# A change to a kernel

A Trainium2 kernel in Tile for eight cores. Each change is traced through the code before it is run; then its result is given, and at the end why.

## The inputs

From the reference program:

~~~python
kernel_name = 'mk_conv_preact_d2_conv_nhwc256_836ebb'
~~~

The reference program's inputs, by name, type and shape, before any split over the cores:

~~~text
x: bfloat16 [1, 128, 256, 256]
L0_conv_nonbatched_bias: bfloat16 [1, 8, 256, 256]
L0_conv_Wq: bfloat16 [256, 256]
L0_conv_Wk: bfloat16 [256, 256]
L0_conv_Wv: bfloat16 [256, 256]
L0_conv_Wg: bfloat16 [256, 256]
L0_conv_gating_bias: bfloat16 [256]
L0_conv_Wo: bfloat16 [256, 256]
L0_conv_bo: bfloat16 [256]
L1_conv_mask: bfloat16 [1, 128, 256]
L1_conv_nonbatched_bias: bfloat16 [1, 8, 256, 256]
L1_conv_w_qkv: bfloat16 [768, 256]
L1_conv_w_gate: bfloat16 [256, 256]
L1_conv_gating_bias: bfloat16 [256]
L1_conv_w_o: bfloat16 [256, 256]
L1_conv_b_o: bfloat16 [256]
~~~

## The kernel

This version passes the check below.

~~~python
import numpy as np
import concourse.libnrt as ln
from concourse import mybir
from concourse.kernels.custom_comms.operand import get_peer_info
BF = mybir.dt.bfloat16
F32 = mybir.dt.float32
AF = mybir.ActivationFunctionType
OP = mybir.AluOpType
AX = mybir.AxisListType
GROUPS = [list(range(8))]
SCALE = 32.0 ** -0.5
NROW = 16
NPAIR = 8
LAG = 4
N_IT = 8 * NPAIR
POOL_SLOTS = (1, 3, 5, 7)
LOGICAL = {a.logical: a for a in (ln.ArmIdentity(k, n=128) for k in range(128))}
def input_shard_spec():
    return {
        "x": (None, ("core_a", "core_b", "hbm"), None, None),
        "L1_conv_mask": (None, ("core_a", "core_b", "hbm"), None),
    }
def col(ap_1d, tile_, nc, eng):
    eng.dma_start(out=tile_, in_=ap_1d.rearrange("(k p) -> p k", p=128))
def kernel(tc, ins, outs):
    nc = tc.nc
    x = ins["x"]
    out = outs[0]
    const = tc.sbuf_pool(name="const", bufs=1)
    cp = const.__enter__()
    work_cm = tc.sbuf_pool(name="work", bufs=2)
    wk = work_cm.__enter__()
    ident = cp.tile([128, 128], BF, name="ident")
    grp = cp.tile([128, 128], F32, name="grp")
    ones_bf = cp.tile([128, 1], BF, name="ones_bf")
    nc.scalar.dma_start(out=ident[:], in_=nc.inline_tensor(np.eye(128, dtype=mybir.dt.np(BF)), name="c_ident")[:, :])
    g = np.kron(np.eye(16), np.ones((8, 8))).astype(np.float32) / (8.0 * 128 * 256)
    nc.scalar.dma_start(out=grp[:], in_=nc.inline_tensor(g, name="c_grp")[:, :])
    nc.vector.memset(ones_bf[:], 1.0)
    x1T = cp.tile([128, 2, NROW * 256], BF, name="x1T")
    expB1 = cp.tile([128, 8, 2, 256], BF, name="expB1")
    W1 = cp.tile([128, 5, 2, 256], BF, name="W1")
    em = cp.tile([128, 2, NROW], F32, name="em")
    bo_b = cp.tile([128, 256], BF, name="bo_b")
    vecs = cp.tile([128, 3, 2], BF, name="vecs")
    gbh = cp.tile([128, 2, 2], F32, name="gbh")
    rec0 = cp.tile([128, NROW * 2, 2, 4], F32, name="rec0")
    rec1 = cp.tile([128, NROW * 2, 2, 4], F32, name="rec1")
    st1 = cp.tile([128, 2, 2, NPAIR], F32, name="st1")
    bmax = cp.tile([128, 2, 4], F32, name="bmax")
    nrm = cp.tile([128, 2, 4], F32, name="nrm")
    l0_cm = tc.sbuf_pool(name="l0", bufs=1)
    lp = l0_cm.__enter__()
    xT = lp.tile([128, 2, NROW * 256], BF, name="xT")
    expB0 = lp.tile([128, 8, 2, 256], BF, name="expB0")
    W0 = lp.tile([128, 5, 2, 256], BF, name="W0")
    st_cm = tc.sbuf_pool(name="st", bufs=1)
    sp = st_cm.__enter__()
    x_nat = sp.tile([128, NROW, 2, 256], BF, name="x_nat")
    wn = sp.tile([128, 2, 5, 2, 256], BF, name="wn")
    bn = sp.tile([128, 2, 8, 2, 256], BF, name="bn")
    mk = sp.tile([NROW, 256], BF, name="mk")
    mke = sp.tile([NROW, 256], BF, name="mke")
    sst = sp.tile([128, 4], F32, name="sst")
    scr = sp.tile([128, 128], F32, name="scr")
    for a, b in ((0, 4), (4, 8), (8, 12), (12, 15), (15, 16)):
        nc.sync.dma_start(out=x_nat[:, a:b], in_=x[0, a:b].rearrange("r (p t) c -> p r t c", t=2))
    wsrc = [
        [ins["L0_conv_Wq"][:, :], ins["L0_conv_Wk"][:, :], ins["L0_conv_Wv"][:, :], ins["L0_conv_Wg"][:, :], ins["L0_conv_Wo"][:, :]],
        [
            ins["L1_conv_w_qkv"][0:256, :],
            ins["L1_conv_w_qkv"][256:512, :],
            ins["L1_conv_w_qkv"][512:768, :],
            ins["L1_conv_w_gate"][:, :],
            ins["L1_conv_w_o"][:, :],
        ],
    ]
    bsrc = [ins["L0_conv_nonbatched_bias"], ins["L1_conv_nonbatched_bias"]]
    def load_w(l):
        return [nc.sync.dma_start(out=wn[:, l, j], in_=wsrc[l][j].rearrange("(b p) c -> p b c", p=128)) for j in range(5)]
    def load_b(l):
        return [
            nc.sync.dma_start(out=bn[:, l, h : h + 4], in_=bsrc[l][0, h : h + 4].rearrange("h (p t) k -> p h t k", t=2))
            for h in range(0, 8, 4)
        ]
    load_w(0)
    bo0 = cp.tile([128, 2], F32, name="bo0")
    psS_cm = tc.psum_pool(name="psS", bufs=2)
    psS = psS_cm.__enter__()
    psP_cm = tc.psum_pool(name="psP", bufs=3)
    psP = psP_cm.__enter__()
    psV_cm = tc.psum_pool(name="psV", bufs=1)
    psV = psV_cm.__enter__()
    ms_cm = tc.manual_schedule(engines={mybir.EngineType.PE, mybir.EngineType.Activation, mybir.EngineType.DVE})
    ms_cm.__enter__()
    zero = cp.tile([128, 512], BF, name="zero")
    nc.vector.memset(zero[:], 0.0)
    warm = psS.tile([128, 2, 2, 256], F32, name="S")
    for w in range(8):
        nc.tensor.matmul(warm[:, 0].rearrange("p a b -> p (a b)"), zero[:, 0:128], zero[:], start=True, stop=True)
    gram2 = psS.tile([128, 2, 2, 256], F32, name="S")
    sums2 = psS.tile([128, 2, 2, 256], F32, name="S")
    gram = [gram2[:, b].rearrange("p a b -> p (a b)") for b in range(2)]
    sums = [sums2[:, b].rearrange("p a b -> p (a b)") for b in range(2)]
    def ppt():
        return psP.tile([128, 512], F32, name="pp")
    def evac(eng, dst, src, scale=None):
        if eng == 0:
            nc.vector.tensor_copy(dst, src) if scale is None else nc.vector.tensor_scalar(dst, src, scale, None, OP.mult)
        else:
            nc.scalar.activation(dst, src, AF.Copy, scale=1.0 if scale is None else scale)
    def x_transposes(p, eng):
        tv = ppt()[:].bitcast(BF).rearrange("p (b c) -> p b c", b=2)
        for b in range(2):
            for i in range(4):
                nc.tensor.transpose(tv[:, b, i * 128 : i * 128 + 128], x_nat[:, 2 * p + i // 2, i % 2, b * 128 : b * 128 + 128], ident[:])
        evac(eng, xT[:, :, p * 512 : p * 512 + 512], tv)
    def prep_w(l, W, j, eng):
        n = min(2, 5 - j)
        tv = ppt()[:].bitcast(BF).rearrange("p (j k e) -> p j k e", j=2, k=2)
        for jj in range(n):
            for k in range(2):
                for b in range(2):
                    nc.tensor.transpose(tv[:, jj, k, b * 128 : b * 128 + 128], wn[:, l, j + jj, b, k * 128 : k * 128 + 128], ident[:])
        evac(eng, W[:, j : j + n], tv[:, 0:n], scale=0.5 if j == 4 else None)
    def prep_b(l, E, h):
        tv = ppt()[:].bitcast(BF).rearrange("p (h k q) -> p h k q", h=2, k=2)
        for hh in range(2):
            for kt in range(2):
                for qt in range(2):
                    nc.tensor.transpose(tv[:, hh, kt, qt * 128 : qt * 128 + 128], bn[:, l, h + hh, qt, kt::2], ident[:])
        nc.scalar.activation(E[:, h : h + 2], tv, AF.Exp)
    def bias_abs(l, hb):
        nc.vector.tensor_reduce(
            bmax[:, l, hb : hb + 1],
            bn[:, l, 2 * hb : 2 * hb + 2].rearrange("p h t k -> p (h t k)"),
            AX.X,
            OP.max,
            apply_absolute_value=True,
        )
    for t in range(2 * NROW):
        for b in range(2):
            blk = x_nat[:, t // 2, t % 2, b * 128 : b * 128 + 128]
            nc.tensor.matmul(gram[b][:, 0:128], blk, blk, start=(t == 0), stop=(t == 31))
            nc.tensor.matmul(sums[b][:, 0:1], blk, ones_bf[:], start=(t == 0), stop=(t == 31))
    for b in range(2):
        nc.vector.tensor_copy(sst[:, b : b + 1], sums[b][:, 0:1])
        pay_last = nc.vector.scalar_tensor_tensor(scr[:], gram[b][:, 0:128], 1.0, ident[:], OP.mult, OP.mult, accum_out=sst[:, 2 + b : 3 + b])
    late = load_b(0)
    with nc.allow_non_contiguous_dma("small vectors"):
        for i, nm in enumerate(("L0_conv_gating_bias", "L0_conv_bo", "L1_conv_gating_bias")):
            late.append(nc.sync.dma_start(out=vecs[:, i], in_=ins[nm][:].rearrange("(k p) -> p k", p=128)))
    late.append(nc.sync.dma_start(out=bo_b[:], in_=ins["L1_conv_b_o"][:].unsqueeze(0).to_broadcast([128, 256])))
    late.append(nc.sync.dma_start(out=mk[:], in_=ins["L1_conv_mask"][0]))
    late += load_w(1) + load_b(1)
    for d in late:
        tc.add_manual_dep(
            d.ins, pay_last.ins.name, mybir.DependencyInfo(mybir.DependencyClass.Sync, mybir.DependencyReason.DATA), reason="load order"
        )
    def gather(l, payload):
        allst = cp.tile([128, 8, 4], F32, name=f"allst{l}")
        with tc.collective(replica_groups=GROUPS, shared_outs=[allst[:]], sems=1) as cc:
            cc.remote_dma_broadcast_einops(allst[:], payload, remote_sem=cc.sems[0], repeat="R p f -> S p R f")
            cc.wait_inc(cc.sems[0], 16, acquire=[allst[:]])
        return allst
    def stats(l, allst):
        tot = wk.tile([128, 4], F32, name="tot")
        nc.vector.tensor_reduce(tot[:], allst[:].rearrange("p r f -> p f r"), AX.X, OP.add)
        pt = ppt()
        nc.tensor.matmul(pt[:, 0:4], grp[:], tot[:], start=True, stop=True)
        mv = wk.tile([128, 4], F32, name="mv")
        nc.vector.tensor_copy(mv[:], pt[:, 0:4])
        var = wk.tile([128, 2], F32, name="var")
        nc.vector.tensor_tensor(var[:], mv[:, 0:2], mv[:, 0:2], OP.mult)
        nc.vector.tensor_tensor(var[:], mv[:, 2:4], var[:], OP.subtract)
        nc.vector.tensor_scalar(var[:], var[:], 0.0, 1e-5, OP.max, OP.add)
        nc.gpsimd.tensor_tensor(nrm[:, l, 0:2], var[:], half[:], OP.pow)
        nc.vector.scalar_tensor_tensor(nrm[:, l, 2:4], mv[:, 0:2], -1.0, nrm[:, l, 0:2], OP.mult, OP.mult)
    half = cp.tile([128, 2], F32, name="half")
    nc.gpsimd.memset(half[:], -0.5)
    allst0 = gather(0, sst[:])
    prep_w(0, W0, 0, 1)
    x_transposes(0, 0)
    prep_w(0, W0, 2, 1)
    x_transposes(1, 0)
    prep_w(0, W0, 4, 1)
    stats(0, allst0)
    prep_b(0, expB0, 0)
    def vec_prep():
        nc.vector.tensor_scalar(gbh[:, 0], vecs[:, 0], 0.5, None, OP.mult)
        nc.vector.tensor_scalar(gbh[:, 1], vecs[:, 2], 0.5, None, OP.mult)
        nc.vector.tensor_copy(bo0[:], vecs[:, 1])
    def mask_prep():
        m1 = sp.tile([NROW, 256], F32, name="m1")
        nc.vector.tensor_scalar(m1[:], mk[:], -1.0, 1e9, OP.add, OP.mult)
        nc.scalar.activation(mke[:], m1[:], AF.Exp)
        t = ppt()[:].bitcast(BF)
        for kt in range(2):
            nc.tensor.transpose(t[:, kt * 16 : kt * 16 + 16], mke[:, kt::2], ident[0:16, 0:16])
        nc.vector.tensor_copy(em[:].rearrange("p k r -> p (k r)"), t[:, 0:32])
    def make_layer(l, src, W, E, rec, finish_pair, extra):
        st = {}
        def get(p):
            return st.setdefault(p, {})
        def xn(p):
            d = get(p)
            d["xn"] = wk.tile([128, 2, 512], BF, name="xn")
            eng = nc.vector if p == 0 else nc.gpsimd
            for k in range(2):
                eng.tensor_scalar(
                    d["xn"][:, k], src[:, k, 512 * p : 512 * p + 512], nrm[:, l, k : k + 1], nrm[:, l, 2 + k : 3 + k], OP.mult, OP.add
                )
        def proj_T(p, j, name, b):
            d = get(p)
            if b == 0:
                d[name] = wk.tile([128, 2, 512], BF, name=name)
            t = ppt()
            for k in range(2):
                nc.tensor.matmul(t[:], W[:, j, k, b * 128 : b * 128 + 128], d["xn"][:, k], start=(k == 0), stop=(k == 1))
            if j == 3:
                nc.scalar.activation(d[name][:, b], t[:], AF.Tanh, bias=gbh[:, l, b : b + 1], scale=0.5)
            else:
                nc.vector.tensor_copy(d[name][:, b], t[:])
        def proj_V(p, half):
            d = get(p)
            if half == 0:
                d["v"] = wk.tile([128, 4, 8, 33], BF, name="v")
                if l == 0:
                    nc.gpsimd.memset(d["v"][:, :, :, 32:33], 1.0)
                else:
                    for r in range(2):
                        nc.gpsimd.tensor_copy(
                            d["v"][:, 2 * r : 2 * r + 2, :, 32], em[:, :, 2 * p + r].unsqueeze(2).to_broadcast([128, 2, 8])
                        )
            t = ppt()
            for tt in range(2):
                for k in range(2):
                    c0 = half * 256 + tt * 128
                    nc.tensor.matmul(t[:, tt * 256 : tt * 256 + 256], d["xn"][:, k, c0 : c0 + 128], W[:, 2, k], start=(k == 0), stop=(k == 1))
            if l == 0:
                nc.vector.tensor_copy(
                    d["v"][:, 2 * half : 2 * half + 2, :, 0:32], t[:].rearrange("p (t h c) -> p t h c", t=2, h=8)
                )
            else:
                for tt in range(2):
                    nc.vector.tensor_scalar(
                        d["v"][:, 2 * half + tt, :, 0:32],
                        t[:, tt * 256 : tt * 256 + 256].rearrange("p (h c) -> p h c", h=8),
                        em[:, tt, 2 * p + half : 2 * p + half + 1],
                        None,
                        OP.mult,
                    )
        def qk(s):
            p, i = divmod(s, 8)
            row, u = divmod(i, 4)
            hg, half = divmod(u, 2)
            d = get(p)
            S = psS.tile([128, 2, 2, 256], F32, name="S")
            for kt in range(2):
                for hh in range(2):
                    a = 32 * (2 * half + hh)
                    nc.tensor.matmul(
                        S[:, hh, kt],
                        d["k"][a : a + 32, hg, row * 256 + kt * 128 : row * 256 + kt * 128 + 128],
                        d["q"][a : a + 32, hg, row * 256 : row * 256 + 256],
                        start=True,
                        stop=True,
                        tile_position=(a, 0),
                    )
            P = wk.tile([128, 2, 2, 256], BF, name="P", bufs=4)
            nc.scalar.activation(P[:], S[:], AF.Exp, scale=SCALE)
            d[("P", i)] = P
        def mult(s):
            p, i = divmod(s, 8)
            hg, half = divmod(i % 4, 2)
            d = get(p)
            P = d.pop(("P", i))
            PB = wk.tile([128, 2, 2, 256], BF, name="PB", bufs=LAG + 3)
            h0 = hg * 4 + half * 2
            eng = nc.gpsimd if i in POOL_SLOTS and s < 8 * NPAIR - 3 else nc.vector
            eng.tensor_tensor(
                PB[:].rearrange("p a b c -> p (a b c)"),
                P[:].rearrange("p a b c -> p (a b c)"),
                E[:, h0 : h0 + 2].rearrange("p a b c -> p (a b c)"),
                OP.mult,
            )
            d[("PB", i)] = PB
        def pv(s):
            p, i = divmod(s, 8)
            row, u = divmod(i, 4)
            hg, half = divmod(u, 2)
            if half == 0:
                return
            d = get(p)
            d["pv"] = psV.tile([128, 2, 4, 33], F32, name="pv")
            for h4 in range(4):
                PB = d[("PB", i - 1 + h4 // 2)]
                for qt in range(2):
                    for kt in range(2):
                        nc.tensor.matmul(
                            d["pv"][:, qt, h4],
                            PB[:, h4 % 2, kt, qt * 128 : qt * 128 + 128],
                            d["v"][:, 2 * row + kt, hg * 4 + h4],
                            start=(kt == 0),
                            stop=(kt == 1),
                        )
            rc = rec[:, (2 * p + row) * 2 + hg]
            nc.vector.reciprocal(rc, d["pv"][:, :, :, 32])
            if hg == 0:
                d["w"] = wk.tile([128, 2, 256], BF, name="w")
            nc.vector.tensor_tensor(
                d["w"][:, :, hg * 128 : hg * 128 + 128].rearrange("p t (h c) -> p t h c", h=4),
                d["pv"][:, :, :, 0:32],
                rc.unsqueeze(3).to_broadcast([128, 2, 4, 32]),
                OP.mult,
            )
            if hg == 1:
                d[("w", row)] = d["w"]
        def g1(p):
            d = get(p)
            d["g1"] = wk.tile([128, 2, 512], BF, name="g1")
            nc.vector.tensor_scalar(d["g1"][:], d["g"][:], 1.0, None, OP.add)
        def gate(p, row):
            d = get(p)
            w = d.pop(("w", row))
            wT = ppt()[:].bitcast(BF)[:, 0:512].rearrange("p (b q) -> p b q", b=2)
            for b in range(2):
                for qt in range(2):
                    nc.tensor.transpose(wT[:, b, qt * 128 : qt * 128 + 128], w[:, qt, b * 128 : b * 128 + 128], ident[:])
            if row == 0:
                d["gT"] = wk.tile([128, 2, 512], BF, name="gT")
            nc.vector.tensor_tensor(
                d["gT"][:, :, row * 256 : row * 256 + 256], wT, d["g1"][:, :, row * 256 : row * 256 + 256], OP.mult
            )
        def run():
            fill = {}
            def at(s, f):
                fill.setdefault(s, []).append(f)
            N = 8 * NPAIR
            for p in range(NPAIR):
                b = 8 * p
                last = p == NPAIR - 1
                for row in range(2):
                    at(b + 4 * row + 3 + LAG + (1 if last and row else 2), lambda p=p, row=row: gate(p, row))
                for n, f in enumerate(finish_pair(p, get)):
                    at(b + 7 + LAG + (2 + n // 2 if last else 4 + n), f)
                at(b + 6, lambda p=p: g1(p))
            for p in range(NPAIR):
                b = 8 * p
                at(b - 7 if p else -3, lambda p=p: xn(p))
                for n, (name, j, blk) in enumerate((("q", 0, 0), ("k", 1, 0), ("q", 0, 1), ("k", 1, 1))):
                    at(b - 3 + n, lambda p=p, j=j, name=name, blk=blk: proj_T(p, j, name, blk))
                for h in range(2):
                    at(b + 1 + h, lambda p=p, h=h: proj_V(p, h))
                for blk in range(2):
                    at(b + 3 + blk, lambda p=p, blk=blk: proj_T(p, 3, "g", blk))
            for k, f in extra:
                at(k, f)
            for s in range(min(fill), max(max(fill), N + LAG) + 1):
                if 0 <= s < N:
                    qk(s)
                if 0 <= s - 1 < N:
                    mult(s - 1)
                for f in fill.get(s, []):
                    f()
                if 0 <= s - LAG < N:
                    pv(s - LAG)
        return run
    def fin0(p, get):
        def piece(b):
            d = get(p)
            t = ppt()
            for k in range(2):
                nc.tensor.matmul(t[:], W0[:, 4, k, b * 128 : b * 128 + 128], d["gT"][:, k], start=(k == 0), stop=(k == 1))
            dst = x1T[:, b, 512 * p : 512 * p + 512]
            nc.vector.scalar_tensor_tensor(
                dst, t[:], bo0[:, b : b + 1], xT[:, b, 512 * p : 512 * p + 512], OP.add, OP.add, accum_out=st1[:, 0, b, p : p + 1]
            )
        def square(b):
            sq = wk.tile([128, 512], BF, name="sq", bufs=1)
            nc.scalar.activation(sq[:], x1T[:, b, 512 * p : 512 * p + 512], AF.Square, accum_out=st1[:, 1, b, p : p + 1])
        return [lambda: piece(0), lambda: piece(1), lambda: square(0), lambda: square(1)]
    extra0 = [(-2, lambda: prep_b(0, expB0, 2)), (-1, vec_prep), (0, lambda: prep_b(0, expB0, 4)), (1, lambda: prep_b(0, expB0, 6))]
    extra0 += [(2 * i, lambda i=i: x_transposes(i + 2, 0)) for i in range(0, 6)]
    extra0 += [(9, mask_prep), (N_IT + 1, lambda: prep_w(1, W1, 0, 1)), (N_IT + 2, lambda: prep_w(1, W1, 2, 1))]
    make_layer(0, xT, W0, expB0, rec0, fin0, extra0)()
    pay1 = wk.tile([128, 4], F32, name="pay1")
    nc.vector.tensor_reduce(pay1[:], st1[:].rearrange("p a b c -> p (a b) c"), AX.X, OP.add)
    allst1 = gather(1, pay1[:])
    prep_w(1, W1, 4, 1)
    prep_b(1, expB1, 0)
    prep_b(1, expB1, 2)
    for l in range(2):
        for hb in range(4):
            bias_abs(l, hb)
    prep_b(1, expB1, 4)
    stats(1, allst1)
    prep_b(1, expB1, 6)
    st_cm.__exit__(None, None, None)
    l0_cm.__exit__(None, None, None)
    rv_cm = tc.sbuf_pool(name="rv", bufs=1)
    rv = rv_cm.__enter__()
    recv = [rv.tile([128, 7, 1024], BF, name=f"recv{i}") for i in range(NPAIR)]
    flag_in = cp.tile([128, 2], F32, name="flag_in")
    flag_all = cp.tile([128, 8, 2], F32, name="flag_all")
    ov = out[0, :, :, :].rearrange("(g r) (p t) c -> p g r t c", r=NROW, t=2)
    with tc.collective(
        replica_groups=GROUPS, shared_outs=[t[:] for t in recv] + [flag_all[:]], sems=NPAIR + 1
    ) as cc:
        def send(i, o):
            for arm in tc.SwitchCoreId([mybir.EngineType.Pool, mybir.EngineType.SP], n=128):
                r = arm.logical % 8
                base = arm.logical - r
                if r != 0:
                    peer = get_peer_info(arm.pa, LOGICAL[base].pa)
                    cc.remote_dma(
                        recv[i][:, r - 1, :],
                        o[:],
                        remote_sem=cc.sems[i],
                        pid=peer.peer_pid,
                        routing_id=peer.peer_routing_id,
                        dma_engine_mask=peer.peer_dma_mask,
                    )
                else:
                    tot = 0
                    for rr in range(1, 8):
                        tot += bin(get_peer_info(LOGICAL[base + rr].pa, arm.pa).peer_dma_mask).count("1")
                    nc.sync.dma_start(
                        out=ov[:, 0, 2 * i : 2 * i + 2].rearrange("p r t c -> p r (t c)"),
                        in_=o[:].rearrange("p (r f) -> p r f", r=2),
                    )
                    cc.wait_inc(cc.sems[i], tot, acquire=[recv[i][:]])
                    for rr in range(2):
                        nc.sync.dma_start(
                            out=ov[:, 1:8, 2 * i + rr].rearrange("p g t c -> p g (t c)"),
                            in_=recv[i][:, :, rr * 512 : rr * 512 + 512],
                        )
        def fin1(p, get):
            def piece(r):
                d = get(p)
                if r == 0:
                    d["o"] = wk.tile([128, 1024], BF, name="o", bufs=3)
                t = ppt()
                for tt in range(2):
                    c0 = r * 256 + tt * 128
                    dst = t[:, tt * 256 : tt * 256 + 256]
                    for k in range(2):
                        nc.tensor.matmul(dst, d["gT"][:, k, c0 : c0 + 128], W1[:, 4, k], start=(k == 0), stop=False, skip_group_check=True)
                    for k in range(2):
                        nc.tensor.matmul(
                            dst[:, k * 128 : k * 128 + 128],
                            x1T[:, k, 512 * p + c0 : 512 * p + c0 + 128],
                            ident[:],
                            start=False,
                            stop=(k == 1),
                            skip_group_check=True,
                        )
                nc.vector.tensor_tensor(
                    d["o"][:, r * 512 : r * 512 + 512].rearrange("p (t c) -> p t c", t=2),
                    t[:].rearrange("p (t c) -> p t c", t=2),
                    bo_b[:].unsqueeze(1).to_broadcast([128, 2, 256]),
                    OP.add,
                )
                if r == 1:
                    send(p, d["o"])
            return [lambda: piece(0), lambda: piece(1)]
        make_layer(1, x1T, W1, expB1, rec1, fin1, [])()
        okc = wk.tile([128, 256], F32, name="okc", bufs=1)
        oks = wk.tile([128, 2], F32, name="oks")
        for l, rec in ((0, rec0), (1, rec1)):
            rf = rec[:].rearrange("p a b c -> p (a b c)")
            nc.vector.tensor_scalar(okc[:], rf, 2.0**40, None, OP.is_le)
            nc.vector.scalar_tensor_tensor(okc[:], rf, 2.0**-60, okc[:], OP.is_ge, OP.mult, accum_out=oks[:, l : l + 1])
        bok = wk.tile([128, 2], F32, name="bok")
        nc.vector.tensor_reduce(bok[:], bmax[:], AX.X, OP.max)
        nc.vector.tensor_scalar(bok[:], bok[:], 40.0, None, OP.is_le)
        nc.vector.tensor_tensor(flag_in[:], oks[:], bok[:], OP.mult)
        cc.remote_dma_broadcast_einops(flag_all[:], flag_in[:], remote_sem=cc.sems[NPAIR], repeat="R p f -> S p R f")
        cc.wait_inc(cc.sems[NPAIR], 16, acquire=[flag_all[:]])
    ms_cm.__exit__(None, None, None)
    rv_cm.__exit__(None, None, None)
    for c in (psV_cm, psP_cm, psS_cm, work_cm, const):
        c.__exit__(None, None, None)
~~~

## The check

Each version is built for the chip and then run in the instruction-level simulator with its race detector on. The run must end, and the outputs must be finite and agree with the reference within bounds. A version can fail by a data race, a semaphore race, a deadlock, NaN or inf, wrong values, a read of memory that it has not written, or a refusal by the build. The simulator fills memory that was never written with NaN and refuses most reads of bytes that still belong to an earlier tile. Tile gives a tile its slot at its first write; tiles of one tag take their slots in the order in which the code first writes them, while other ready work may be reordered; a deadlock over slots is found when the kernel is built.

## Change 1, to the kernel above

~~~diff
--- before.py
+++ after.py
@@ -47,7 +47,7 @@
     rec0 = cp.tile([128, NROW * 2, 2, 4], F32, name="rec0")
     rec1 = cp.tile([128, NROW * 2, 2, 4], F32, name="rec1")
     st1 = cp.tile([128, 2, 2, NPAIR], F32, name="st1")
-    bmax = cp.tile([128, 2, 4], F32, name="bmax")
+    bmax = cp.tile([128, 2], F32, name="bmax")
     nrm = cp.tile([128, 2, 4], F32, name="nrm")
     l0_cm = tc.sbuf_pool(name="l0", bufs=1)
     lp = l0_cm.__enter__()
@@ -115,6 +115,13 @@
             for i in range(4):
                 nc.tensor.transpose(tv[:, b, i * 128 : i * 128 + 128], x_nat[:, 2 * p + i // 2, i % 2, b * 128 : b * 128 + 128], ident[:])
         evac(eng, xT[:, :, p * 512 : p * 512 + 512], tv)
+    def x_transposes2(p, eng):
+        tv = psS.tile([128, 2, 2, 256], F32, name="S")[:].rearrange("p a b c -> p (a b c)").bitcast(BF).rearrange("p (b c) -> p b c", b=2)
+        for b in range(2):
+            for i in range(8):
+                nc.tensor.transpose(tv[:, b, i * 128 : i * 128 + 128], x_nat[:, 2 * p + i // 2, i % 2, b * 128 : b * 128 + 128], ident[:])
+        for b in range(2):
+            evac(eng if b == 0 else 0, xT[:, b, p * 512 : p * 512 + 1024], tv[:, b])
     def prep_w(l, W, j, eng):
         n = min(2, 5 - j)
         tv = ppt()[:].bitcast(BF).rearrange("p (j k e) -> p j k e", j=2, k=2)
@@ -130,14 +137,16 @@
                 for qt in range(2):
                     nc.tensor.transpose(tv[:, hh, kt, qt * 128 : qt * 128 + 128], bn[:, l, h + hh, qt, kt::2], ident[:])
         nc.scalar.activation(E[:, h : h + 2], tv, AF.Exp)
-    def bias_abs(l, hb):
-        nc.vector.tensor_reduce(
-            bmax[:, l, hb : hb + 1],
-            bn[:, l, 2 * hb : 2 * hb + 2].rearrange("p h t k -> p (h t k)"),
-            AX.X,
-            OP.max,
-            apply_absolute_value=True,
-        )
+    babs = {}
+    def bias_abs(l):
+        half_ = bn[:, l].rearrange("p (g h) t k -> p g (h t k)", g=2)
+        m1 = sp.tile([128, 2048], BF, name="bm1")
+        nc.gpsimd.tensor_tensor(m1[:], half_[:, 0], half_[:, 1], OP.abs_max)
+        m2 = sp.tile([128, 1024], BF, name=f"bm2_{l}")
+        nc.gpsimd.tensor_tensor(m2[:], m1[:, 0:1024], m1[:, 1024:2048], OP.abs_max)
+        babs[l] = m2
+    def bias_abs_end(l):
+        nc.vector.tensor_reduce(bmax[:, l : l + 1], babs[l][:], AX.X, OP.max, apply_absolute_value=True)
     for t in range(2 * NROW):
         for b in range(2):
             blk = x_nat[:, t // 2, t % 2, b * 128 : b * 128 + 128]
@@ -168,24 +177,26 @@
         nc.vector.tensor_reduce(tot[:], allst[:].rearrange("p r f -> p f r"), AX.X, OP.add)
         pt = ppt()
         nc.tensor.matmul(pt[:, 0:4], grp[:], tot[:], start=True, stop=True)
-        mv = wk.tile([128, 4], F32, name="mv")
-        nc.vector.tensor_copy(mv[:], pt[:, 0:4])
+        mv = cp.tile([128, 2], F32, name=f"mv{l}")
+        nc.vector.tensor_copy(mv[:], pt[:, 0:2])
+        mvs[l] = mv
         var = wk.tile([128, 2], F32, name="var")
-        nc.vector.tensor_tensor(var[:], mv[:, 0:2], mv[:, 0:2], OP.mult)
-        nc.vector.tensor_tensor(var[:], mv[:, 2:4], var[:], OP.subtract)
-        nc.vector.tensor_scalar(var[:], var[:], 0.0, 1e-5, OP.max, OP.add)
+        nc.vector.scalar_tensor_tensor(var[:], mv[:], -1.0, mv[:], OP.mult, OP.mult)
+        nc.vector.scalar_tensor_tensor(var[:], pt[:, 2:4], 1e-5, var[:], OP.add, OP.add)
         nc.gpsimd.tensor_tensor(nrm[:, l, 0:2], var[:], half[:], OP.pow)
-        nc.vector.scalar_tensor_tensor(nrm[:, l, 2:4], mv[:, 0:2], -1.0, nrm[:, l, 0:2], OP.mult, OP.mult)
+    mvs = {}
     half = cp.tile([128, 2], F32, name="half")
     nc.gpsimd.memset(half[:], -0.5)
     allst0 = gather(0, sst[:])
     prep_w(0, W0, 0, 1)
     x_transposes(0, 0)
     prep_w(0, W0, 2, 1)
-    x_transposes(1, 0)
+    stats(0, allst0)
+    x_transposes(1, 1)
     prep_w(0, W0, 4, 1)
-    stats(0, allst0)
+    x_transposes2(2, 1)
     prep_b(0, expB0, 0)
+    x_transposes2(4, 1)
     def vec_prep():
         nc.vector.tensor_scalar(gbh[:, 0], vecs[:, 0], 0.5, None, OP.mult)
         nc.vector.tensor_scalar(gbh[:, 1], vecs[:, 2], 0.5, None, OP.mult)
@@ -205,9 +216,15 @@
         def xn(p):
             d = get(p)
             d["xn"] = wk.tile([128, 2, 512], BF, name="xn")
-            eng = nc.vector if p == 0 else nc.gpsimd
+            if p == 0:
+                for k in range(2):
+                    nc.vector.tensor_scalar(
+                        d["xn"][:, k], src[:, k, 0:512], mvs[l][:, k : k + 1], nrm[:, l, k : k + 1], OP.subtract, OP.mult
+                    )
+                nc.vector.scalar_tensor_tensor(nrm[:, l, 2:4], mvs[l][:], -1.0, nrm[:, l, 0:2], OP.mult, OP.mult)
+                return
             for k in range(2):
-                eng.tensor_scalar(
+                nc.gpsimd.tensor_scalar(
                     d["xn"][:, k], src[:, k, 512 * p : 512 * p + 512], nrm[:, l, k : k + 1], nrm[:, l, 2 + k : 3 + k], OP.mult, OP.add
                 )
         def proj_T(p, j, name, b):
@@ -277,7 +294,7 @@
             P = d.pop(("P", i))
             PB = wk.tile([128, 2, 2, 256], BF, name="PB", bufs=LAG + 3)
             h0 = hg * 4 + half * 2
-            eng = nc.gpsimd if i in POOL_SLOTS and s < 8 * NPAIR - 3 else nc.vector
+            eng = nc.gpsimd if i in POOL_SLOTS and 4 <= s < 8 * NPAIR - 3 else nc.vector
             eng.tensor_tensor(
                 PB[:].rearrange("p a b c -> p (a b c)"),
                 P[:].rearrange("p a b c -> p (a b c)"),
@@ -349,7 +366,7 @@
                 b = 8 * p
                 at(b - 7 if p else -3, lambda p=p: xn(p))
                 for n, (name, j, blk) in enumerate((("q", 0, 0), ("k", 1, 0), ("q", 0, 1), ("k", 1, 1))):
-                    at(b - 3 + n, lambda p=p, j=j, name=name, blk=blk: proj_T(p, j, name, blk))
+                    at(b - 3 + n + (1 if p == 0 and n >= 2 else 0), lambda p=p, j=j, name=name, blk=blk: proj_T(p, j, name, blk))
                 for h in range(2):
                     at(b + 1 + h, lambda p=p, h=h: proj_V(p, h))
                 for blk in range(2):
@@ -380,9 +397,9 @@
             sq = wk.tile([128, 512], BF, name="sq", bufs=1)
             nc.scalar.activation(sq[:], x1T[:, b, 512 * p : 512 * p + 512], AF.Square, accum_out=st1[:, 1, b, p : p + 1])
         return [lambda: piece(0), lambda: piece(1), lambda: square(0), lambda: square(1)]
-    extra0 = [(-2, lambda: prep_b(0, expB0, 2)), (-1, vec_prep), (0, lambda: prep_b(0, expB0, 4)), (1, lambda: prep_b(0, expB0, 6))]
-    extra0 += [(2 * i, lambda i=i: x_transposes(i + 2, 0)) for i in range(0, 6)]
-    extra0 += [(9, mask_prep), (N_IT + 1, lambda: prep_w(1, W1, 0, 1)), (N_IT + 2, lambda: prep_w(1, W1, 2, 1))]
+    extra0 = [(2, vec_prep), (-1, lambda: bias_abs(0)), (0, lambda: prep_b(0, expB0, 2)), (1, lambda: prep_b(0, expB0, 4)), (2, lambda: prep_b(0, expB0, 6))]
+    extra0 += [(4, lambda: x_transposes(6, 0)), (6, lambda: x_transposes(7, 0))]
+    extra0 += [(9, mask_prep), (N_IT - 2, lambda: bias_abs(1)), (N_IT + 1, lambda: prep_w(1, W1, 0, 1)), (N_IT + 2, lambda: prep_w(1, W1, 2, 1))]
     make_layer(0, xT, W0, expB0, rec0, fin0, extra0)()
     pay1 = wk.tile([128, 4], F32, name="pay1")
     nc.vector.tensor_reduce(pay1[:], st1[:].rearrange("p a b c -> p (a b) c"), AX.X, OP.add)
@@ -390,11 +407,10 @@
     prep_w(1, W1, 4, 1)
     prep_b(1, expB1, 0)
     prep_b(1, expB1, 2)
-    for l in range(2):
-        for hb in range(4):
-            bias_abs(l, hb)
+    bias_abs_end(0)
     prep_b(1, expB1, 4)
     stats(1, allst1)
+    bias_abs_end(1)
     prep_b(1, expB1, 6)
     st_cm.__exit__(None, None, None)
     l0_cm.__exit__(None, None, None)
@@ -472,8 +488,7 @@
             nc.vector.tensor_scalar(okc[:], rf, 2.0**40, None, OP.is_le)
             nc.vector.scalar_tensor_tensor(okc[:], rf, 2.0**-60, okc[:], OP.is_ge, OP.mult, accum_out=oks[:, l : l + 1])
         bok = wk.tile([128, 2], F32, name="bok")
-        nc.vector.tensor_reduce(bok[:], bmax[:], AX.X, OP.max)
-        nc.vector.tensor_scalar(bok[:], bok[:], 40.0, None, OP.is_le)
+        nc.vector.tensor_scalar(bok[:], bmax[:], 40.0, None, OP.is_le)
         nc.vector.tensor_tensor(flag_in[:], oks[:], bok[:], OP.mult)
         cc.remote_dma_broadcast_einops(flag_all[:], flag_in[:], remote_sem=cc.sems[NPAIR], repeat="R p f -> S p R f")
         cc.wait_inc(cc.sems[NPAIR], 16, acquire=[flag_all[:]])
~~~

### Trace

1. The hunks in order.
   - `bmax` shrinks from `[128, 2, 4]` to `[128, 2]`.
   - `x_transposes2` is new: psS tag `S`, 16 transposes, evacuations on two engines.
   - `bias_abs` moves to `nc.gpsimd` with `abs_max`, using sp tiles `bm1`, `bm2_0`, `bm2_1`. `bias_abs_end` does the final DVE reduction.
   - `stats` puts `mv{l}` in the const pool, drops the clamp, and no longer writes `nrm[:, l, 2:4]`.
   - `stats(0, ...)` moves earlier, x pair 1 evacuates on ACT, and pairs 2 to 5 go through `x_transposes2`.
   - `xn(0)` uses `mvs[l]` and writes `nrm[:, l, 2:4]`.
   - `mult` keeps Pool only for `4 <= s`.
   - q and k block 1 of pair 0 move one step later.
   - `extra0` is retimed, bias calls are replaced, and `bok` reads `bmax` directly.

2. `bmax`. The writes are `bmax[:, l : l + 1]` for l = 0 and 1, filling both columns. The only read is `nc.vector.tensor_scalar(bok[:], bmax[:], 40.0, None, OP.is_le)`, shape `[128, 2]` on both sides. Both writes precede it in the code. Closed.

3. `x_transposes2` geometry. An `S` tile is 2·2·256·4 = 4096 bytes, two banks. As BF it has 2048 elements, and `(b c)` with b=2 gives 1024 elements, exactly one bank, per b. Eight transposes of 128 columns fill 1024, in even unit-step runs as the PSUM page requires. For p=2, `2 * p + i // 2` covers rows 4 to 7, and the destination is columns 1024 to 2047. For p=4 it covers rows 8 to 11 and columns 2048 to 3071. Extras cover pairs 6 and 7, direct calls 0 and 1. All eight pairs are written once, and the row-major order (row, t, 128) matches the original.

4. Does it collide in PSUM? ACT reads `tv[:, 0]`, bank one; DVE reads `tv[:, 1]`, bank two. PE writes bank one fully, then bank two. The Trainium skill's PSUM page makes a collision a matter of the same bank and quadrant, so the two evacuations may overlap, and Tile orders each after its bank's transposes. Bf16 reads are legal at element alignment. The transpose leaves accumulation bits in some state, but `qk` begins every product with `start=True`. Closed.

5. Slots of `S` (two). First writes run warm, gram2, sums2, x2(2), x2(4), qk(0). With slots a and b: warm a, gram2 b, sums2 a after warm. The next two need gram2 and sums2 released; their DVE readers (`sst` copies and the `accum_out` op) come earlier in DVE order. qk(0) needs an x2 tile's ACT and DVE evacuations, both emitted before it. No cycle comes from here.

6. Could the earlier `stats(0, allst0)` stall into a cycle? PE then waits in `grp` matmul for `tot`, which waits for the gather, which needs `sst`. `sst` depends on the Gram matmuls, all earlier on PE and DVE. The three `pp` slots before it hold prep_w (ACT), x pair 0 (DVE) and prep_w (ACT), each evacuated by an earlier-emitted instruction. Prep_b then waits on bias DMAs that depend only on `pay_last`. No waiter sits ahead of its producer.

7. `stats` arithmetic. `(mv * -1) * mv` is minus the squared mean. `(pt[:, 2:4] + 1e-5) + var` is E[x²] − mean² + 1e-5. One input is PSUM and one SBUF, which is legal for VectorE. `pt` is read twice within one tile's life, before its release. Without the clamp, could `pow` meet a negative base? The averages run over 8·128·256 = 262144 values in fp32; a rounding excess beyond 1e-5 would need a variance tiny beside the squared mean. The inputs come from `setup_float32`, whose body is not printed; ordinary spread keeps this positive. A small reservation remains here.

8. Name `mvs`. `mvs = {}` runs after `def stats` but before the first call, so the closure finds it. `mvs[0]` and `mvs[1]` are set before `make_layer(0, ...)()` and `make_layer(1, ...)()`. The const tiles `mv0` and `mv1` have distinct names, so neither waits for the other.

9. `xn`. For p=0, `(x - mean) * rstd` equals the former `x * rstd - mean * rstd`. Both pointer scalars are fp32 and so share a dtype, as the DVE scalar page demands. Is `nrm[:, l, 2:4]` written before Pool reads it? `xn(0)` is at step −3 and `xn(1)` at 8−7 = 1, so the write is traced first, and Tile adds the DVE-to-Pool wait. The xT source of `xn(1)` is x_transposes(1, 1); `xn(2)` at step 9 reads columns from x2(2); `xn(6)` at 41 and `xn(7)` at 49 follow extras at 4 and 6. Closed.

10. Shifted projections. q0 is at −3, k0 at −2, q1 at −3+2+1 = 0, k1 at 1. qk(0) and qk(1) have hg=0 and read block 0 only. qk(2) has hg=1, is issued at the head of step 2, and reads block 1, written in steps 0 and 1. Just in time. In step −3, `xn` is appended to the list before `proj_T`. Middle pairs are unchanged.

11. Bias heads. prep_b for 2, 4, 6 is traced in steps 0, 1, 2. `mult(s - 1)` runs ahead of the fills: mult(1) in step 2 uses heads 2 and 3; mult(2) in step 3 uses 4 and 5; mult(3) in step 4 uses 6 and 7. Each is written two steps before its read; heads 0 and 1 come before the loop. With `4 <= s`, slots 1 and 3 of the first pair go to DVE, whose operands are ordinary SBUF BF tiles.

12. `vec_prep` at step 2. The first reader of `gbh` is `proj_T(0, 3, ...)` at step 3. `bo0` is first read at 7+4+4 = 15. `vecs` come by DMA. Closed by one step for `gbh`.

13. `bias_abs`. `half_` is `[128, 2, 2048]`, since 4·2·256 = 2048. `m1` 2048, `m2` 1024, reduced to one column. Bf16 maxima of bf16 values lose nothing, and the final reduction takes absolute values again. All operands are SBUF, as GpSimd requires. Each Q7 core rereads only its own partitions. `bm1` has one slot: the second use at N_IT−2 = 62 waits for `bm2_0`, which waits for nothing later. `babs[0]` and `babs[1]` are set inside layer 0's run, before either `bias_abs_end`. Whether the builder accepts `abs_max` on that engine, the Trainium skill does not say; the same engine already runs `pow` there, which proves little about this op.

14. Space. During layer 0, const is about 34944, work 61888, l0 29696 and st 45600 + 8192 = 53792: 180320 bytes against about 212,800. The tight phase is with rv: 8·7·1024·2 = 114688, plus 34944 and 61888, giving 211520. There the change removes two work `mv` slots (2·32) and adds two const tiles (2·32), and `bmax` still pads to 32, so the delta is zero. The st tiles are gone by then. It fits.

15. Pool exits. `st_cm` closes after `bias_abs_end(1)` and `prep_b(1, expB1, 6)` are traced, so the bm tiles' last readers precede the reuse by `recv`. No semaphore of either collective is altered.

16. Weighing. No certain fault stands. The riskiest new access is block 1 of q and k in qk(2), closed by `at(b - 3 + n + (1 if p == 0 and n >= 2 else 0), ...)` placing them in steps 0 and 1. The remaining doubts are acceptance of `abs_max` and the missing clamp. The forecast is a pass.

Verdict before the run: it passes the check (chance of passing: 84 in 100).

### Result

The version was refused by the build.

~~~text
AssertionError: tensor_tensor on nc.gpsimd: abs_max with in0 dt.bfloat16, in1 dt.bfloat16 and out dt.bfloat16 has no Pool-engine datapath: with a floating-point out the Pool engine runs only pow, or add, subtract and mult on floating-point inputs (neuron-cc: NCC_IBIR766 "the Pool engine only supports pow/add/subtract/mult for float TensorTensor", or NCC_IXCG966 / NCC_IXCG083 when in0 is a 32- or 64-bit integer); use nc.vector.tensor_tensor
~~~

## Trying a fix

The message refuses a `tensor_tensor` on `nc.gpsimd` with `abs_max`, bfloat16 in and out: for floating-point output the Pool engine runs only pow, add, subtract and mult. The trace left this open as a doubt. The change set it off by rewriting `bias_abs`, formerly a `nc.vector.tensor_reduce`, as two such calls: `half_[:, 0]` with `half_[:, 1]` into `m1`, then the two halves of `m1` into `m2`. The first call traced, from `bias_abs(0)` at step -1, stops the build; the second has the same slip. A repair can supply an engine that takes the maximum of magnitudes. None of the four permitted operations is a maximum, so both calls move to `nc.vector`, as the message advises. The two-stage fold, `bias_abs_end` and the new timing stay.

~~~diff
--- before.py
+++ after.py
@@ -142,7 +142,7 @@
         half_ = bn[:, l].rearrange("p (g h) t k -> p g (h t k)", g=2)
         m1 = sp.tile([128, 2048], BF, name="bm1")
-        nc.gpsimd.tensor_tensor(m1[:], half_[:, 0], half_[:, 1], OP.abs_max)
+        nc.vector.tensor_tensor(m1[:], half_[:, 0], half_[:, 1], OP.abs_max)
         m2 = sp.tile([128, 1024], BF, name=f"bm2_{l}")
-        nc.gpsimd.tensor_tensor(m2[:], m1[:, 0:1024], m1[:, 1024:2048], OP.abs_max)
+        nc.vector.tensor_tensor(m2[:], m1[:, 0:1024], m1[:, 1024:2048], OP.abs_max)
         babs[l] = m2
     def bias_abs_end(l):
~~~

Both refused calls leave Pool, with shapes and space unchanged. On the manually ordered DVE, `bias_abs(0)` at step -1 waits for bias loads that depend only on `pay_last`, already earlier there; `bias_abs(1)` at step 62 waits for loads under the same condition. Thus no cycle arises, and the `bm1` reuse follows DVE order. The refusal came early in tracing, so a later fault, in the retimed `S` tiles or the unclamped variance, may still be hidden; that is the smaller weight. Chance of passing: 86 in 100.

The patched version stopped with an error in the simulator.

~~~text
concourse.bass_interp.WorkerFailure: Worker process crashed during simulation: 1 (exit code 1), 2 (exit code 1), 3 (exit code 1), 4 (exit code 1), 5 (exit code 1), 6 (exit code 1), 7 (exit code 1), 8 (exit code 1)
Worker 1 raised NotImplementedError: DVE TensorTensor wait:S[DMAHW4_88]>=32 out=[dt.bfloat16@bm1_441_set:[[2048, 128], [1, 2048]]] in=[dt.bfloat16@bn_129_set:[[8192, 128], [1, 2048]], dt.bfloat16@bn_129_set+2048:[[8192, 128], [1, 2048]]] op=AluOpType.abs_max  update:S[DVE_88]++1 layer=timed_kernel: abs_max has no VectorE implementation on trn2 (neuron-cc rejects it); use GpSimd
(The other workers' errors are in this exception's `raised`, and on stderr.)
~~~

### A second try, on top of the first

The first try fell short: its build refusal is gone, but `abs_max` has no VectorE implementation on trn2 either. Worker 1 names the `TensorTensor` writing `bm1` from two 2048-element halves of `bn[:, 0]`. That message's advice to use GpSimd meets the earlier refusal, which covers floating-point output, so this operation suits neither engine here. The second fold, from `m1` into `m2`, has the same slip. The cause is therefore the operation itself, which the change put in place of a reduction. A repair can take the magnitude maximum by a form the unchanged kernel already ran: DVE `tensor_reduce` with `OP.max` and `apply_absolute_value=True`. Reducing `half_` along its last axis gives two fp32 maxima per layer in `m2`, which `bias_abs_end` folds into one `bmax` column. A plain `OP.max` fold would lose large negative biases.

~~~diff
--- before.py
+++ after.py
@@ -141,8 +141,6 @@
     def bias_abs(l):
         half_ = bn[:, l].rearrange("p (g h) t k -> p g (h t k)", g=2)
-        m1 = sp.tile([128, 2048], BF, name="bm1")
-        nc.vector.tensor_tensor(m1[:], half_[:, 0], half_[:, 1], OP.abs_max)
-        m2 = sp.tile([128, 1024], BF, name=f"bm2_{l}")
-        nc.vector.tensor_tensor(m2[:], m1[:, 0:1024], m1[:, 1024:2048], OP.abs_max)
+        m2 = sp.tile([128, 2], F32, name=f"bm2_{l}")
+        nc.vector.tensor_reduce(m2[:], half_, AX.X, OP.max, apply_absolute_value=True)
         babs[l] = m2
     def bias_abs_end(l):
~~~

Both `abs_max` calls vanish. The replacement uses the engine, operation and absolute-value option of the passing kernel; a reduction from three dimensions to two already appears in `stats`. The early passes at steps -1 and 62 and the late `bias_abs_end` remain, and the `st` pool shrinks. The build finished in the first try, which weighs against a slot deadlock. A numerical fault or race further into the run could still be hidden, a modest risk. Chance of passing: 90 in 100.

The patched version passed the check.

The run confirms that the DVE `tensor_reduce` from `half_` into a two-column `m2` is accepted and that the outputs agree on the drawn inputs; the patched version was not run on a chip. The patch cures the fault. The bias maxima go only into `flag_all`, which no printed line copies to `out`, so agreement of `out` does not test their values. The patch gives up the Pool share of the bias test and the bfloat16 folds, while the early passes and `bias_abs_end` stay. The dropped clamp in `stats` was tested only on these inputs.

## Why change 1 failed

Two rules decide the case, both stated by the messages. With a floating-point output, a Pool `tensor_tensor` may run only pow, add, subtract or mult. On trn2 VectorE has no `tensor_tensor` form of `abs_max` either, so no change of engine alone could mend these bfloat16 folds. Before the change, `bias_abs` took its magnitudes through the absolute-value option of a DVE reduction, and the kernel's Pool `tensor_tensor` calls used only `OP.pow` and `OP.mult`.

On a chip. The build refuses this version, so no program exists and nothing reaches a chip.

The trace in hindsight. Step 13 reached the two Pool lines and checked shapes, exactness, memory and slots. It left acceptance of `abs_max` open, and step 16 kept that as a doubt beside a forecast of a pass. Step 16's "No certain fault stands" is therefore false, and the access it called the riskiest, block 1 of q and k, is not what either message names. The operation code was the untested part: `abs_max` was new to the kernel as a `tensor_tensor` operation, on any engine. The first try moved it to DVE without evidence beyond the message's advice, and its run showed the second limit.

Step 7's reservation about the dropped clamp did not come true: the patched version keeps `stats` as the change left it and passed on the drawn inputs. Steps 10 to 12, on the retimed projections, bias heads and `vec_prep`, hold. Step 14's total for layer 0 counts the larger `bm1` and `bm2` tiles, and does not bear on the result.

To carry over. When a change brings in a new elementwise operation or moves one to another engine, check its operation code together with its input and output dtypes on each candidate engine: a floating-point `tensor_tensor` on Pool allows only pow, add, subtract and mult, and on trn2 VectorE has no `abs_max` there either, so a maximum of magnitudes can go through `tensor_reduce` with `apply_absolute_value=True`.
